# A change to a kernel

A Trainium2 kernel in raw Bass. Each change is traced through the code before it is run; then its result is given, and at the end why.

## The inputs

The reference program's inputs, by name, type and shape:

~~~text
x: float32 [32, 32, 256]
cond_2048: float32 [32, 256]
L0_cond_W_ih: float32 [256, 768]
L0_cond_W_hh: float32 [256, 768]
L0_cond_b_ih: float32 [768]
L0_cond_b_hh: float32 [768]
L1_cond_coupling: float32 [256, 256]
L1_cond_bias: float32 [256]
~~~

## The kernel

This version passes the check below.

~~~python
from contextlib import ExitStack
import concourse.bass as bass
from concourse import mybir
P = 128
B = 32
HALVES = 2
W = HALVES * B
WSCALE = 256.0
UNROLL = 7
XFIRST = 3
DT = 0.01
HALF = 0.5 * DT
EPS = 0.08
ALPHA = 0.7
BETA = 0.8
CLAMP = 20.0
X = HALF * EPS * BETA
GAM = DT * EPS / 6.0
E_SHARE = 1 + 2 * (1 - X) + 2 * (1 - X + X * X) + (1 - 2 * X + 2 * X**2 - 2 * X**3)
P_OF_P0 = 1.0 - GAM * E_SHARE * BETA
P_CONST = GAM * E_SHARE * ALPHA
P_OF_Q = [GAM * (1 - 2 * X + 2 * X**2 - 2 * X**3), GAM * (2 - 2 * X + 2 * X**2), GAM * (2 - 2 * X), GAM]
STEP = [HALF, HALF, DT, DT / 6.0]
UNIT = [WSCALE / s for s in STEP]
SHIFT = [0.0, 1.0, 1.0, 2.0 / 3.0]
BASE_OF_E = [0.0, -HALF * HALF * EPS, -DT * HALF * EPS * (1 - X), -DT * DT * EPS / 6 * (1 - X + X * X)]
BASE_OF_P0 = [UNIT[s] * (-STEP[s] - BETA * BASE_OF_E[s]) for s in range(4)]
BASE_CONST = [UNIT[s] * ALPHA * BASE_OF_E[s] for s in range(4)]
BASE_OF_Q = [
    [],
    [UNIT[1] * (1 - HALF * HALF * EPS)],
    [UNIT[2] * (1 + DT * HALF * EPS * X), UNIT[2] * -DT * HALF * EPS],
    [UNIT[3] * (-1 / 3 - DT * DT * EPS / 6 * X * X), UNIT[3] * (1 / 3 + DT * DT * EPS / 6 * X),
     UNIT[3] * (2 / 3 - DT * DT * EPS / 6)],
]
SELF = [1 + HALF, SHIFT[1] + HALF, SHIFT[2] + DT, SHIFT[3] + 1 / 3 + DT / 6]
def build(nc, x_in, cond_in, wih_in, whh_in, biases_in, coup_in, fbias_in, out):
    f32 = mybir.dt.float32
    f16 = mybir.dt.float16
    ALU = mybir.AluOpType
    ACT = mybir.ActivationFunctionType
    T = x_in.shape[1]
    N3 = wih_in.shape[2]
    ND = coup_in.shape[2]
    ctx = ExitStack()
    with ctx:
        def sb(name, shape, dt=f32):
            return ctx.enter_context(nc.sbuf_tensor(name, shape, dt))
        def pb(name):
            return ctx.enter_context(nc.psum_tensor(name, [P, 512], f32))
        def sem(name):
            return ctx.enter_context(nc.semaphore(name))
        x = sb("x", [P, T * W])
        xhl = sb("xhl", [P, T * 2 * W], f16)
        outb = sb("outb", [P, T * W])
        wih = sb("wih", [P, 2, N3])
        whh = sb("whh", [P, 2, N3])
        coup = sb("coup", [P, 2, ND])
        fbias = sb("fbias", [P, HALVES])
        brow = sb("brow", [P, N3])
        wih1, wih2 = sb("wih1", [P, 2, N3], f16), sb("wih2", [P, 2, N3], f16)
        whh1, whh2 = sb("whh1", [P, 2, N3], f16), sb("whh2", [P, 2, N3], f16)
        cp1, cp2 = sb("cp1", [P, 2, ND], f16), sb("cp2", [P, 2, ND], f16)
        bsp = sb("bsp", [P, N3], f16)
        pick_both, pick_ih, pick_hh = sb("pick_both", [P, B], f16), sb("pick_ih", [P, B], f16), sb("pick_hh", [P, B], f16)
        h, h1, h2 = sb("h", [P, W]), sb("h1", [P, W], f16), sb("h2", [P, W], f16)
        tr, tz, z, n = sb("tr", [P, W]), sb("tz", [P, W]), sb("z", [P, W]), sb("n", [P, W])
        rh, npre, dhn, zd = sb("rh", [P, W]), sb("npre", [P, W]), sb("dhn", [P, W]), sb("zd", [P, W])
        qraw = sb("qraw", [P, W])
        q = [sb(f"q{s}", [P, W]) for s in range(4)]
        p0, praw = sb("p0", [P, W]), sb("praw", [P, W])
        t1, t2 = sb("t1", [P, W], f16), sb("t2", [P, W], f16)
        sq, cub = sb("sq", [P, W]), sb("cub", [P, W])
        xb, drive = sb("xb", [P, W]), sb("drive", [P, W])
        sdrive, sdrive1 = sb("sdrive", [P, W]), sb("sdrive1", [P, W])
        sp0 = {s: sb(f"sp0_{s}", [P, W]) for s in (2, 3)}
        sq0 = {s: sb(f"sq0_{s}", [P, W]) for s in (2, 3)}
        base = [[sb(f"base{s}_{r}", [P, W]) for r in range(s + 1)] for s in range(4)]
        pq0 = sb("pq0", [P, W])
        pacc0 = sb("pacc0", [P, W])
        pacc = [sb(f"pacc_{r}", [P, W]) for r in range(3)]
        ps_first, ps_other = pb("ps_c_first"), pb("ps_c_other")
        ps_c = [ps_first, ps_other, ps_other, ps_other]
        ps_r, ps_z, ps_h, ps_i = pb("ps_r"), pb("ps_z"), pb("ps_h"), pb("ps_i")
        t32, q_act = pb("t32")[:, 0:W], pb("q_act")[:, 0:W]
        ld_x0, ld_x, ld_coup, ld_b, ld_state, ld_fb = (sem(k) for k in (
            "ld_x0", "ld_x", "ld_coup", "ld_b", "ld_state", "ld_fb"))
        ld_wih, ld_whh = [sem(f"ld_wih{k}") for k in range(2)], [sem(f"ld_whh{k}") for k in range(2)]
        brow_zero, picks, picks0, tables = sem("brow_zero"), sem("picks"), sem("picks0"), sem("tables")
        hi_x0, hi_wih, hi_whh, hi_coup, hi_b, hi_h = (sem(k) for k in ("hi_x0", "hi_wih", "hi_whh", "hi_coup", "hi_b", "hi_h"))
        lo_x0, lo_wih, lo_whh, lo_coup, lo_b, lo_h = (sem(k) for k in ("lo_x0", "lo_wih", "lo_whh", "lo_coup", "lo_b", "lo_h"))
        g_rz, g_h, g_r, g_rh, g_np, g_n, g_d, g_z, g_zd, g_hn, g_h1, g_xb, g_dr = (
            sem("g0_" + k) for k in ("rz", "h", "r", "rh", "np", "n", "d", "z", "zd", "hn", "h1", "xb", "dr"))
        rh_ready, h2_ready, qraw_ready, p0_ready, seed0_ready = (
            sem(k) for k in ("rh_ready", "h2_ready", "qraw_ready", "p0_ready", "seed0_ready"))
        sdrive_ready = sem("sdrive_ready")
        qact_ready = [sem(f"qact_ready{s}") for s in range(4)]
        seed_ready = [seed0_ready] + [sem(f"seed_ready{s}") for s in range(1, 4)]
        ps_c_open = sem("ps_c_open")
        tr_ready, zpre_ready, tz_ready, z_ready, m_ready, npre_ready, n_ready, dhn_ready, zd_ready, h_ready = (
            sem(k) for k in ("tr_ready", "zpre_ready", "tz_ready", "z_ready", "m_ready", "npre_ready", "n_ready", "dhn_ready",
                             "zd_ready", "h_ready"))
        h1_ready, sdrive0_ready = sem("h1_ready"), sem("sdrive0_ready")
        xlo_ready, xb_ready, drive_ready, xh_ready = (sem(k) for k in ("xlo_ready", "xb_ready", "drive_ready", "xh_ready"))
        sdrive1_ready = sem("sdrive1_ready")
        q_ready = [sem(f"q_ready{s}") for s in range(4)]
        t1_ready = [sem(f"t1_ready{s}") for s in range(4)]
        t32_ready = [sem(f"t32_ready{s}") for s in range(4)]
        t2_ready = [sem(f"t2_ready{s}") for s in range(4)]
        c_ready = [sem(f"c_ready{s}") for s in range(4)]
        sq_ready = [sem(f"sq_ready{s}") for s in range(4)]
        cub_ready = [sem(f"cub_ready{s}") for s in range(4)]
        sp0_ready = {s: sem(f"sp0_ready{s}") for s in (2, 3)}
        sq0_ready = {s: sem(f"sq0_ready{s}") for s in (2, 3)}
        base_ready = [[sem(f"base_ready{s}_{r}") for r in range(s + 1)] for s in range(4)]
        pq0_ready = sem("pq0_ready")
        pacc_ready = [sem(f"pacc_ready{r}") for r in range(3)]
        praw_ready = sem("praw_ready")
        out_ready, stored = sem("out_ready"), sem("stored")
        def at(t, width):
            return bass.ds(t * width, width)
        def xs(t):
            return x[:, at(t, W)]
        def xhi(t):
            return xhl[:, bass.ds(t * 2 * W, W)]
        def xlo(t):
            return xhl[:, bass.ds(t * 2 * W + W, W)]
        def loop(eng, body):
            start = T - 2 - (T - 3) // UNROLL * UNROLL
            for i in range(1, start):
                body(i)
            with eng.Fori(0, (T - 2 - start) // UNROLL) as r:
                i = eng.snap(r * UNROLL + start)
                for j in range(UNROLL):
                    body(i + j)
            body(T - 2, before_last_gru=True)
            body(T - 1, last_gru=True)
            body(T, last=True)
        block = ctx.enter_context(nc.Block())
        @block.sync
        def _(sp):
            sp.dma_start(h[:, :], cond_in).then_inc(ld_state, 16)
            for k in range(2):
                sp.dma_start(wih[:, k, :], wih_in[:, k, :]).then_inc(ld_wih[k], 16)
            for k in range(2):
                sp.dma_start(whh[:, k, :], whh_in[:, k, :]).then_inc(ld_whh[k], 16)
            sp.dma_start(coup[:, :, :], coup_in).then_inc(ld_coup, 16)
            sp.dma_start(x[:, XFIRST * W :], x_in[:, XFIRST:, :].rearrange("p t w -> p (t w)")).then_inc(ld_x, 16)
            def body(k):
                sp.wait_ge(out_ready, k)
                sp.dma_start(out[bass.ds(k - 1, 1), :, :].rearrange("o p w -> p (o w)"), outb[:, at(k - 1, W)]).then_inc(stored, 16)
            with sp.Fori(1, T + 1) as k:
                body(k)
            sp.wait_ge(stored, 16 * T)
        @block.gpsimd
        def _(pool):
            pool.memset(brow[:, :], 0.0).then_inc(brow_zero, 1)
            pool.memset(pick_both[:, :], 1.0).then_inc(picks, 1)
            pool.memset(pick_ih[:, :], 0.0).then_inc(picks0, 1)
            pool.memset(pick_hh[:, :], 0.0).then_inc(picks0, 1)
            pool.wait_ge(picks0, 2)
            for r in (0, 64):
                pool.memset(pick_ih[r : r + 32, :], 1.0).then_inc(picks, 1)
                pool.memset(pick_hh[r + 32 : r + 64, :], 1.0).then_inc(picks, 1)
            pool.wait_ge(g_h1, 1)
            pool.tensor_tensor(h2[:, :], h[:, :], h1[:, :], ALU.subtract).then_inc(h2_ready, 1)
            def body(i, before_last_gru=False, last_gru=False, last=False):
                first = isinstance(i, int) and i == 1
                pool.tensor_tensor(outb[:, at(i - 1, W)], xs(i - 1), h[:, :], ALU.add).then_inc(xh_ready, 1)
                for s in (2, 3):
                    pool.wait_ge(sp0_ready[s], i)
                    pool.tensor_tensor(base[s][0][:, :], sp0[s][:, :], sdrive[:, :], ALU.add).then_inc(base_ready[s][0], 1)
                    pool.wait_ge(sq0_ready[s], i)
                    pool.wait_ge(base_ready[s][0], i)
                    pool.tensor_tensor(base[s][1][:, :], sq0[s][:, :], base[s][0][:, :], ALU.add).then_inc(base_ready[s][1], 1)
                    if s == 2 and not first:
                        prev = outb[:, at(i - 2, W)]
                        pool.tensor_tensor(prev, prev, q[0][:, :], ALU.add).then_inc(out_ready, 1)
                if last:
                    return
                pool.wait_ge(pq0_ready, i)
                pool.tensor_tensor(pacc[0][:, :], pacc0[:, :], pq0[:, :], ALU.add).then_inc(pacc_ready[0], 1)
                pool.wait_ge(n_ready, i)
                pool.tensor_tensor(dhn[:, :], h[:, :], n[:, :], ALU.subtract).then_inc(dhn_ready, 1)
                pool.wait_ge(dhn_ready, i)
                pool.wait_ge(z_ready, i)
                pool.tensor_tensor(zd[:, :], z[:, :], dhn[:, :], ALU.mult).then_inc(zd_ready, 1)
                pool.wait_ge(zd_ready, i)
                pool.tensor_tensor(h[:, :], n[:, :], zd[:, :], ALU.add).then_inc(h_ready, 1)
                pool.wait_ge(h_ready, i)
                pool.wait_ge(xb_ready, i)
                pool.tensor_tensor(drive[:, :], xb[:, :], h[:, :], ALU.add).then_inc(drive_ready, 1)
                if not (before_last_gru or last_gru):
                    pool.tensor_tensor(xlo(i + 2), xs(i + 2), xhi(i + 2), ALU.subtract).then_inc(xlo_ready, 1)
                if not last_gru:
                    pool.wait_ge(h1_ready, i)
                    pool.tensor_tensor(h2[:, :], h[:, :], h1[:, :], ALU.subtract).then_inc(h2_ready, 1)
            loop(pool, body)
            pool.wait_ge(q_ready[0], T + 1)
            pool.wait_ge(xh_ready, T)
            pool.tensor_tensor(outb[:, at(T - 1, W)], outb[:, at(T - 1, W)], q[0][:, :], ALU.add).then_inc(out_ready, 1)
        @block.tensor
        def _(pe):
            r_cols, z_cols, n_cols = 0, HALVES, 2 * HALVES
            def mm(ps, half, w, k, tile, mov, start):
                return pe.matmul(ps[:, half * B : (half + 1) * B], w[:, k, tile * P : (tile + 1) * P], mov,
                                 start=start, stop=True, skip_group_check=True)
            def x_part(ps, first_tile, t, pick):
                for half in range(HALVES):
                    tile = first_tile + half
                    pe.matmul(ps[:, half * B : (half + 1) * B], bsp[:, tile * P : (tile + 1) * P], pick[:, :],
                              start=half == 0, stop=True, skip_group_check=True)
                    for k in range(2):
                        xk = [xhl[:, bass.ds(t * 2 * W + part * W + k * B, B)] for part in range(2)]
                        mm(ps, half, wih1, k, tile, xk[0], False)
                        mm(ps, half, wih2, k, tile, xk[0], False)
                        last = mm(ps, half, wih1, k, tile, xk[1], False)
                return last
            def hn_bias():
                for half in range(HALVES):
                    tile = n_cols + half
                    last = pe.matmul(ps_h[:, half * B : (half + 1) * B], bsp[:, tile * P : (tile + 1) * P], pick_hh[:, :],
                                     start=half == 0, stop=True, skip_group_check=True)
                return last
            def h_part(ps, first_tile, parts=(1, 2)):
                for part in parts:
                    for half in range(HALVES):
                        tile = first_tile + half
                        for k in range(2):
                            if part == 1:
                                mm(ps, half, whh1, k, tile, h1[:, k * B : (k + 1) * B], False)
                                last = mm(ps, half, whh2, k, tile, h1[:, k * B : (k + 1) * B], False)
                            else:
                                last = mm(ps, half, whh1, k, tile, h2[:, k * B : (k + 1) * B], False)
                return last
            pe.wait_ge(picks, 5)
            pe.wait_ge(lo_b, 1)
            for ps in (ps_first, ps_other):
                for half in range(HALVES):
                    pe.matmul(ps[:, half * B : (half + 1) * B], bsp[:, 0:P], pick_both[:, :], start=half == 0, stop=True,
                              skip_group_check=True).then_inc(ps_c_open, 1)
            pe.wait_ge(lo_x0, 1)
            pe.wait_ge(lo_wih, 2)
            x_part(ps_r, r_cols, 0, pick_both)
            x_part(ps_i, n_cols, 0, pick_ih)
            x_part(ps_z, z_cols, 0, pick_both)
            hn_bias()
            pe.wait_ge(lo_whh, 2)
            pe.wait_ge(lo_h, 1)
            h_part(ps_r, r_cols)
            h_part(ps_z, z_cols).then_inc(g_rz, 1)
            h_part(ps_h, n_cols).then_inc(g_h, 1)
            pe.wait_ge(g_z, 1)
            x_part(ps_r, r_cols, 1, pick_both)
            x_part(ps_z, z_cols, 1, pick_both)
            pe.wait_ge(g_np, 1)
            x_part(ps_i, n_cols, 1, pick_ih)
            hn_bias()
            pe.wait_ge(h2_ready, 1)
            h_part(ps_r, r_cols)
            h_part(ps_h, n_cols).then_inc(rh_ready, 1)
            def coupling_hi(ps):
                for half in range(HALVES):
                    for k in range(2):
                        tk = t1[:, k * B : (k + 1) * B]
                        mm(ps, half, cp1, k, half, tk, False)
                        mm(ps, half, cp2, k, half, tk, False)
            def coupling_lo(ps):
                for half in range(HALVES):
                    for k in range(2):
                        last = mm(ps, half, cp1, k, half, t2[:, k * B : (k + 1) * B], False)
                return last
            pe.wait_ge(lo_coup, 1)
            def body(i, before_last_gru=False, last_gru=False, last=False):
                first = isinstance(i, int) and i == 1
                for s in range(4):
                    pe.wait_ge(seed_ready[s], i)
                    pe.wait_ge(t1_ready[s], i)
                    coupling_hi(ps_c[s])
                    pe.wait_ge(t2_ready[s], i)
                    coupling_lo(ps_c[s]).then_inc(c_ready[s], 1)
                    if last:
                        continue
                    if s == 0:
                        h_part(ps_z, z_cols).then_inc(zpre_ready, 1)
                        if not last_gru:
                            pe.wait_ge(tr_ready, i)
                            if not first:
                                pe.wait_ge(xlo_ready, i - 1)
                            x_part(ps_r, r_cols, i + 1, pick_both)
                    if last_gru:
                        continue
                    if s == 1:
                        pe.wait_ge(tz_ready, i)
                        x_part(ps_z, z_cols, i + 1, pick_both)
                    if s == 2:
                        pe.wait_ge(npre_ready, i)
                        x_part(ps_i, n_cols, i + 1, pick_ih)
                        hn_bias()
                    if s == 3:
                        pe.wait_ge(h1_ready, i)
                        h_part(ps_r, r_cols, (1,))
                        h_part(ps_h, n_cols, (1,))
                        pe.wait_ge(h2_ready, i + 1)
                        h_part(ps_r, r_cols, (2,))
                        h_part(ps_h, n_cols, (2,)).then_inc(rh_ready, 1)
            loop(pe, body)
        @block.scalar
        def _(act):
            act.dma_start(x[:, 0 : XFIRST * W], x_in[:, 0:XFIRST, :].rearrange("p t w -> p (t w)")).then_inc(ld_x0, 16)
            act.wait_ge(brow_zero, 1)
            act.dma_start(brow[0:P:32, :], biases_in).then_inc(ld_b, 16)
            act.dma_start(fbias[:, :], fbias_in).then_inc(ld_fb, 16)
            def affine(out_, in_, scale, shift=0.0):
                return act.activation(out_, in_, ACT.Copy, scale=scale, bias=shift)
            def x_and_bias(t):
                for k in range(HALVES):
                    last = act.activation(xb[:, k * B : (k + 1) * B], x[:, bass.ds(t * W + k * B, B)], ACT.Identity,
                                          bias=fbias[:, k : k + 1])
                return last
            act.wait_ge(picks, 1)
            act.activation(tr[:, 0:B], pick_both[:, :], ACT.Tanh).then_inc(tables, 1)
            act.wait_ge(ld_state, 16)
            affine(h1[:, :], h[:, :], 1.0).then_inc(hi_h, 1)
            act.wait_ge(ld_x0, 16)
            xv = x[:, 0 : XFIRST * W].rearrange("p (t w) -> p t w", w=W)
            xhlv = xhl[:, 0 : XFIRST * 2 * W].rearrange("p (t a w) -> p t a w", a=2, w=W)
            affine(xhlv[:, :, 0, :], xv, 1.0).then_inc(hi_x0, 1)
            act.wait_ge(ld_b, 16)
            affine(bsp[:, :], brow[:, :], WSCALE).then_inc(hi_b, 1)
            for k in range(2):
                act.wait_ge(ld_wih[k], 16)
                affine(wih1[:, k, :], wih[:, k, :], WSCALE).then_inc(hi_wih, 1)
            for k in range(2):
                act.wait_ge(ld_whh[k], 16)
                affine(whh1[:, k, :], whh[:, k, :], WSCALE).then_inc(hi_whh, 1)
            act.wait_ge(ld_coup, 16)
            affine(cp1[:, :, :], coup[:, :, :], WSCALE).then_inc(hi_coup, 1)
            act.wait_ge(ld_fb, 16)
            x_and_bias(0).then_inc(g_xb, 1)
            act.wait_ge(g_rz, 1)
            act.activation(tr[:, :], ps_r[:, 0:W], ACT.Tanh, scale=0.5 / WSCALE).then_inc(g_r, 1)
            act.activation(tz[:, :], ps_z[:, 0:W], ACT.Tanh, scale=0.5 / WSCALE).then_inc(g_r, 1)
            act.wait_ge(g_r, 2)
            affine(z[:, :], tz[:, :], 0.5, 0.5).then_inc(g_z, 1)
            act.wait_ge(g_np, 1)
            act.activation(n[:, :], npre[:, :], ACT.Tanh, scale=1.0 / WSCALE).then_inc(g_n, 1)
            act.wait_ge(g_hn, 1)
            affine(h1[:, :], h[:, :], 1.0).then_inc(g_h1, 1)
            act.wait_ge(g_dr, 1)
            affine(sdrive[:, :], drive[:, :], WSCALE).then_inc(sdrive_ready, 1)
            affine(sdrive1[:, :], drive[:, :], WSCALE, BASE_CONST[1]).then_inc(sdrive_ready, 1)
            def body(i, before_last_gru=False, last_gru=False, last=False):
                first = isinstance(i, int) and i == 1
                for s in range(4):
                    act.wait_ge(qact_ready[s], i)
                    act.activation(t1[:, :], q_act, ACT.Tanh).then_inc(t1_ready[s], 1)
                    act.activation(t32, q_act, ACT.Tanh).then_inc(t32_ready[s], 1)
                    if s == 0:
                        act.wait_ge(q_ready[0], i)
                    act.activation(sq[:, :], q_act if s else q[0][:, :], ACT.Square,
                                   scale=(STEP[s] / 3) ** 0.5).then_inc(sq_ready[s], 1)
                    if s == 0:
                        if not last:
                            act.wait_ge(rh_ready, i)
                            act.activation(tr[:, :], ps_r[:, 0:W], ACT.Tanh, scale=0.5 / WSCALE).then_inc(tr_ready, 1)
                        act.wait_ge(p0_ready, i)
                        for r in (2, 3):
                            affine(sp0[r][:, :], p0[:, :], BASE_OF_P0[r], BASE_CONST[r]).then_inc(sp0_ready[r], 1)
                            affine(sq0[r][:, :], q[0][:, :], BASE_OF_Q[r][0]).then_inc(sq0_ready[r], 1)
                    if last:
                        continue
                    if s == 1:
                        affine(pacc0[:, :], p0[:, :], P_OF_P0, P_CONST)
                        affine(pq0[:, :], q[0][:, :], P_OF_Q[0]).then_inc(pq0_ready, 1)
                        act.wait_ge(zpre_ready, i)
                        act.activation(tz[:, :], ps_z[:, 0:W], ACT.Tanh, scale=0.5 / WSCALE).then_inc(tz_ready, 1)
                        act.wait_ge(tz_ready, i)
                        affine(z[:, :], tz[:, :], 0.5, 0.5).then_inc(z_ready, 1)
                        act.wait_ge(npre_ready, i)
                        act.activation(n[:, :], npre[:, :], ACT.Tanh, scale=1.0 / WSCALE).then_inc(n_ready, 1)
                    if s == 2:
                        if first:
                            act.wait_ge(ld_x, 16)
                        if not (before_last_gru or last_gru):
                            affine(xhi(i + 2), xs(i + 2), 1.0)
                        x_and_bias(i).then_inc(xb_ready, 1)
                    if s == 3:
                        if not last_gru:
                            act.wait_ge(h_ready, i)
                            affine(h1[:, :], h[:, :], 1.0).then_inc(h1_ready, 1)
                        act.wait_ge(drive_ready, i)
                        affine(sdrive[:, :], drive[:, :], WSCALE).then_inc(sdrive0_ready, 1)
                        affine(sdrive1[:, :], drive[:, :], WSCALE, BASE_CONST[1]).then_inc(sdrive1_ready, 1)
            loop(act, body)
        @block.vector
        def _(dve):
            def stt(out_, in0, scalar, in1, op0=ALU.mult, op1=ALU.add):
                return dve.scalar_tensor_tensor(out_, in0, scalar, in1, op0, op1)
            def clip(out_, in_):
                return dve.tensor_scalar(out_, in_, CLAMP, -CLAMP, ALU.min, ALU.max)
            def seed_0():
                return stt(ps_c[0][:, 0:W], p0[:, :], BASE_OF_P0[0], sdrive[:, :])
            dve.wait_ge(ld_state, 16)
            dve.tensor_copy(q_act, h[:, :]).then_inc(qact_ready[0], 1)
            dve.tensor_copy(qraw[:, :], h[:, :]).then_inc(qraw_ready, 1)
            dve.tensor_copy(p0[:, :], h[:, :]).then_inc(p0_ready, 1)
            dve.wait_ge(hi_h, 1)
            dve.tensor_tensor(h2[:, :], h[:, :], h1[:, :], ALU.subtract).then_inc(lo_h, 1)
            dve.wait_ge(hi_x0, 1)
            xv = x[:, 0 : XFIRST * W].rearrange("p (t w) -> p t w", w=W)
            xhlv = xhl[:, 0 : XFIRST * 2 * W].rearrange("p (t a w) -> p t a w", a=2, w=W)
            dve.tensor_tensor(xhlv[:, :, 1, :], xv, xhlv[:, :, 0, :], ALU.subtract).then_inc(lo_x0, 1)
            dve.wait_ge(hi_b, 1)
            stt(bsp[64:128, :], brow[64:128, :], WSCALE, bsp[64:128, :], op1=ALU.subtract).then_inc(lo_b, 1)
            for k in range(2):
                dve.wait_ge(hi_wih, k + 1)
                stt(wih2[:, k, :], wih[:, k, :], WSCALE, wih1[:, k, :], op1=ALU.subtract).then_inc(lo_wih, 1)
            for k in range(2):
                dve.wait_ge(hi_whh, k + 1)
                stt(whh2[:, k, :], whh[:, k, :], WSCALE, whh1[:, k, :], op1=ALU.subtract).then_inc(lo_whh, 1)
            dve.wait_ge(hi_coup, 1)
            stt(cp2[:, :, :], coup[:, :, :], WSCALE, cp1[:, :, :], op1=ALU.subtract).then_inc(lo_coup, 1)
            dve.wait_ge(g_h, 1)
            dve.wait_ge(g_r, 2)
            stt(rh[:, :], tr[:, :], 1.0, ps_h[:, 0:W], ALU.add, ALU.mult).then_inc(g_rh, 1)
            dve.wait_ge(g_rh, 1)
            stt(npre[:, :], rh[:, :], 0.5, ps_i[:, 0:W]).then_inc(g_np, 1)
            dve.wait_ge(g_n, 1)
            dve.tensor_tensor(dhn[:, :], h[:, :], n[:, :], ALU.subtract).then_inc(g_d, 1)
            dve.wait_ge(g_d, 1)
            dve.wait_ge(g_z, 1)
            dve.tensor_tensor(zd[:, :], z[:, :], dhn[:, :], ALU.mult).then_inc(g_zd, 1)
            dve.wait_ge(g_zd, 1)
            dve.tensor_tensor(h[:, :], n[:, :], zd[:, :], ALU.add).then_inc(g_hn, 1)
            dve.wait_ge(g_hn, 1)
            dve.wait_ge(g_xb, 1)
            dve.tensor_tensor(drive[:, :], xb[:, :], h[:, :], ALU.add).then_inc(g_dr, 1)
            dve.wait_ge(sdrive_ready, 2)
            dve.wait_ge(ps_c_open, 4)
            seed_0().then_inc(seed0_ready, 1)
            def base_term(s, r, i):
                dve.wait_ge(base_ready[s][r], i)
                return stt(base[s][r + 1][:, :], q[r][:, :], BASE_OF_Q[s][r], base[s][r][:, :]).then_inc(base_ready[s][r + 1], 1)
            def tanh_rest(s, i):
                dve.wait_ge(t32_ready[s], i)
                dve.tensor_tensor(t2[:, :], t32[:, :], t1[:, :], ALU.subtract).then_inc(t2_ready[s], 1)
            def advance(s, i, dst, dst_ready, act_ready):
                dve.wait_ge(c_ready[s], i)
                dve.wait_ge(cub_ready[s], i)
                stt(q_act, ps_c[s][:, 0:W], STEP[s] / WSCALE, cub[:, :], op1=ALU.subtract).then_inc(act_ready, 1)
                stt(dst[:, :], ps_c[s][:, 0:W], STEP[s] / WSCALE, cub[:, :], op1=ALU.subtract).then_inc(dst_ready, 1)
            def cube(s, i):
                dve.wait_ge(sq_ready[s], i)
                dve.wait_ge(q_ready[s], i)
                stt(cub[:, :], sq[:, :], SELF[s], q[s][:, :], ALU.subtract, ALU.mult).then_inc(cub_ready[s], 1)
            def seed(s, i):
                dve.wait_ge(q_ready[s], i)
                dve.wait_ge(base_ready[s][s], i)
                stt(ps_c[s][:, 0:W], q[s][:, :], -SHIFT[s] * UNIT[s], base[s][s][:, :]).then_inc(seed_ready[s], 1)
            def body(i, before_last_gru=False, last_gru=False, last=False):
                first = isinstance(i, int) and i == 1
                dve.wait_ge(qraw_ready, i)
                if first:
                    dve.tensor_copy(q[0][:, :], qraw[:, :]).then_inc(q_ready[0], 1)
                else:
                    clip(q[0][:, :], qraw[:, :]).then_inc(q_ready[0], 1)
                tanh_rest(0, i)
                if not first:
                    dve.wait_ge(sdrive1_ready, i - 1)
                stt(base[1][0][:, :], p0[:, :], BASE_OF_P0[1], sdrive1[:, :]).then_inc(base_ready[1][0], 1)
                cube(0, i)
                base_term(1, 0, i)
                advance(0, i, q[1], q_ready[1], qact_ready[1])
                if not last:
                    dve.wait_ge(tr_ready, i)
                    stt(rh[:, :], tr[:, :], 1.0, ps_h[:, 0:W], ALU.add, ALU.mult).then_inc(m_ready, 1)
                seed(1, i)
                tanh_rest(1, i)
                cube(1, i)
                if not last:
                    dve.wait_ge(m_ready, i)
                    stt(npre[:, :], rh[:, :], 0.5, ps_i[:, 0:W]).then_inc(npre_ready, 1)
                base_term(2, 1, i)
                advance(1, i, q[2], q_ready[2], qact_ready[2])
                base_term(3, 1, i)
                seed(2, i)
                tanh_rest(2, i)
                cube(2, i)
                base_term(3, 2, i)
                if not last:
                    dve.wait_ge(pacc_ready[0], i)
                    stt(pacc[1][:, :], q[1][:, :], P_OF_Q[1], pacc[0][:, :]).then_inc(pacc_ready[1], 1)
                advance(2, i, q[3], q_ready[3], qact_ready[3])
                if not last:
                    dve.wait_ge(pacc_ready[1], i)
                    stt(pacc[2][:, :], q[2][:, :], P_OF_Q[2], pacc[1][:, :]).then_inc(pacc_ready[2], 1)
                seed(3, i)
                tanh_rest(3, i)
                if not last:
                    dve.wait_ge(pacc_ready[2], i)
                    stt(praw[:, :], q[3][:, :], P_OF_Q[3], pacc[2][:, :]).then_inc(praw_ready, 1)
                cube(3, i)
                if not last:
                    dve.wait_ge(praw_ready, i)
                    clip(p0[:, :], praw[:, :]).then_inc(p0_ready, 1)
                advance(3, i, qraw, qraw_ready, qact_ready[0])
                if not last:
                    dve.wait_ge(p0_ready, i + 1)
                    dve.wait_ge(sdrive0_ready, i)
                    seed_0().then_inc(seed0_ready, 1)
            loop(dve, body)
            dve.wait_ge(qraw_ready, T + 1)
            dve.wait_ge(out_ready, T - 1)
            clip(q[0][:, :], qraw[:, :]).then_inc(q_ready[0], 1)
def kernel(x, cond_2048, L0_cond_W_ih, L0_cond_W_hh, L0_cond_b_ih, L0_cond_b_hh, L1_cond_coupling, L1_cond_bias):
    import concourse.bacc as bacc
    import numpy as np
    from concourse.bass_utils import run_bass_kernel_spmd
    def features_first(a):
        a = np.asarray(a)
        return np.ascontiguousarray(np.moveaxis(a.reshape(HALVES, P, *a.shape[1:]), 0, 1))
    x, cond = np.asarray(x), np.asarray(cond_2048)
    nb, T, D = x.shape
    xt = features_first(x.transpose(2, 1, 0))
    arrays = {
        "x": np.ascontiguousarray(xt.transpose(0, 2, 1, 3)).reshape(P, T, W),
        "cond": features_first(cond.T).reshape(P, W),
        "wih": features_first(L0_cond_W_ih),
        "whh": features_first(L0_cond_W_hh),
        "biases": np.stack([L0_cond_b_ih, L0_cond_b_hh] * 2),
        "coup": features_first(np.asarray(L1_cond_coupling).T),
        "fbias": features_first(L1_cond_bias).reshape(P, HALVES),
    }
    nc = bacc.Bacc("TRN2", target_bir_lowering=False, num_devices=1)
    args = [nc.dram_tensor(k + "_dram", a.shape, mybir.dt.from_np(a.dtype), kind="ExternalInput").ap() for k, a in arrays.items()]
    out = nc.dram_tensor("out_dram", (T, P, W), mybir.dt.from_np(np.dtype("float32")), kind="ExternalOutput").ap()
    build(nc, *args, out)
    got = run_bass_kernel_spmd(nc, [{k + "_dram": a for k, a in arrays.items()}], core_ids=[0]).results[0]["out_dram"]
    return np.ascontiguousarray(np.asarray(got).reshape(T, P, HALVES, nb).transpose(3, 0, 2, 1)).reshape(nb, T, D)
~~~

## The check

Each version is built for the chip and then run in the instruction-level simulator with its race detector on. The run must end, and the outputs must be finite and agree with the reference within bounds. A version can fail by a data race, a semaphore race, a deadlock, NaN or inf, wrong values, a read of memory that it has not written, or a refusal by the build. The simulator fills memory that was never written with NaN and refuses most reads of bytes that still belong to an earlier tile.

## Change 1, to the kernel above

~~~diff
--- before.py
+++ after.py
@@ -164,8 +164,13 @@
                 pool.memset(pick_hh[r + 32 : r + 64, :], 1.0).then_inc(picks, 1)
             pool.wait_ge(g_h1, 1)
             pool.tensor_tensor(h2[:, :], h[:, :], h1[:, :], ALU.subtract).then_inc(h2_ready, 1)
+            def add_q0(i):
+                step = outb[:, at(i - 2, W)]
+                pool.tensor_tensor(step, step, q[0][:, :], ALU.add).then_inc(out_ready, 1)
             def body(i, before_last_gru=False, last_gru=False, last=False):
                 first = isinstance(i, int) and i == 1
+                if not (first or last_gru or last):
+                    pool.tensor_tensor(xlo(i + 1), xs(i + 1), xhi(i + 1), ALU.subtract).then_inc(xlo_ready, 1)
                 pool.tensor_tensor(outb[:, at(i - 1, W)], xs(i - 1), h[:, :], ALU.add).then_inc(xh_ready, 1)
                 for s in (2, 3):
                     pool.wait_ge(sp0_ready[s], i)
@@ -173,10 +178,8 @@
                     pool.wait_ge(sq0_ready[s], i)
                     pool.wait_ge(base_ready[s][0], i)
                     pool.tensor_tensor(base[s][1][:, :], sq0[s][:, :], base[s][0][:, :], ALU.add).then_inc(base_ready[s][1], 1)
-                    if s == 2 and not first:
-                        prev = outb[:, at(i - 2, W)]
-                        pool.tensor_tensor(prev, prev, q[0][:, :], ALU.add).then_inc(out_ready, 1)
                 if last:
+                    add_q0(i)
                     return
                 pool.wait_ge(pq0_ready, i)
                 pool.tensor_tensor(pacc[0][:, :], pacc0[:, :], pq0[:, :], ALU.add).then_inc(pacc_ready[0], 1)
@@ -190,8 +193,8 @@
                 pool.wait_ge(h_ready, i)
                 pool.wait_ge(xb_ready, i)
                 pool.tensor_tensor(drive[:, :], xb[:, :], h[:, :], ALU.add).then_inc(drive_ready, 1)
-                if not (before_last_gru or last_gru):
-                    pool.tensor_tensor(xlo(i + 2), xs(i + 2), xhi(i + 2), ALU.subtract).then_inc(xlo_ready, 1)
+                if not first:
+                    add_q0(i)
                 if not last_gru:
                     pool.wait_ge(h1_ready, i)
                     pool.tensor_tensor(h2[:, :], h[:, :], h1[:, :], ALU.subtract).then_inc(h2_ready, 1)
@@ -464,6 +467,10 @@
                 if first:
                     dve.tensor_copy(q[0][:, :], qraw[:, :]).then_inc(q_ready[0], 1)
                 else:
+                    if last:
+                        dve.wait_ge(out_ready, T - 2)
+                    else:
+                        dve.wait_ge(h2_ready, i)
                     clip(q[0][:, :], qraw[:, :]).then_inc(q_ready[0], 1)
                 tanh_rest(0, i)
                 if not first:
~~~

### Trace

1. The diff, hunk by hunk.
 - Hunk 1 (pool): adds `add_q0(i)`, which adds `q[0]` into `outb[:, at(i - 2, W)]` and increments `out_ready`. It also adds, at the top of `body`, `xlo(i + 1)` from `xs(i + 1)` and `xhi(i + 1)`, incrementing `xlo_ready` unless `first`, `last_gru` or `last`.
 - Hunk 2 (pool): drops the add of `q[0]` after `base[2][1]`; in the last body calls `add_q0(i)` after both `s` trips.
 - Hunk 3 (pool): drops `xlo(i + 2)` after `drive`; calls `add_q0(i)` there unless `first`.
 - Hunk 4 (vector): before `clip(q[0], qraw)`, waits `out_ready >= T - 2` in the last body, else `h2_ready >= i`.

2. Which columns does `xlo` now cover? Before, bodies 1..T-3 wrote `xlo(i + 2)`, columns 3..T-1. Now bodies 2..T-2 write `xlo(i + 1)`, columns 3..T-1. Columns 0..2 come from `lo_x0`. The coverage is identical, with T-3 increments in both.

3. Does PE's count still hold? PE waits `xlo_ready >= i - 1` in body i and reads column i+1. Body 2 of the pool gives count 1 for column 3; body i gives i-1 for column i+1; body T-2 gives T-3 for column T-1. PE in body T-1 skips this block. Each count matches its column.

4. Is `xhi(i + 1)` written before the pool reads it at the top of body i? ACT writes it in body i-1 at s = 2: `affine(xhi(i + 2), xs(i + 2), 1.0)`, followed on the same queue by `x_and_bias(i).then_inc(xb_ready, 1)`. The pool waited `xb_ready >= i - 1` in body i-1, before `drive`. For i = 2, that is `xb_ready >= 1` in body 1. ACT's queue is strict FIFO by the Trainium skill's page on PSUM, so the later increment covers the earlier write. For i = T-2, `xhi(T - 1)` comes from body T-3, which is neither special body. The read of `xs(3)` needs `ld_x`; ACT waited for it in body 1 before its `xb_ready` increment, so the same wait carries it.

5. Could the later `xlo` make a cycle? Its position is after body i-1's `h2`, and it has no wait of its own. PE first needs it in body i, s = 0; to reach that point PE has already passed `pe.wait_ge(h2_ready, i)` in body i-1. The pool reaches `xlo` directly after that `h2`, so no cycle appears.

6. `add_q0(i)` reads `q[0]`. Does it read the value of body i? DVE writes it with `q_ready[0]` reaching i. ACT waits `q_ready[0] >= i`, then issues `sq0[2]`, whose increment the pool awaits through `sq0_ready[2] >= i` in the `s` loop. That wait remains in every body and precedes both new call sites. The value is right for column i-2, as before.

7. Can DVE overwrite `q[0]` in body i+1 before the later `add_q0(i)` has read it? Formerly `pacc_ready[0]` followed the add in pool order and DVE awaited it. The add now comes after `pacc`, so that wait no longer covers it. The new line in DVE's body i+1 is `dve.wait_ge(h2_ready, i + 1)`, in that body's own numbering. Increments of `h2_ready`: one in the prologue, then one per body 1..T-2. Value i+1 is the `h2` of body i.
 - That `h2` follows `add_q0(i)` in the pool. Consecutive Pool instructions are no barrier between cores, the Trainium skill's GPSIMD reference warns, but each core finishes its share of one instruction before the next, and an instruction completes only when all eight cores have finished. Both operations span all 128 partitions, so `h2` complete means every core is past `add_q0(i)`.

8. Numbers for step 7. DVE body 2 waits for 2: prologue plus body 1. Body 3 waits for 3: body 2's `h2`, behind `add_q0(2)`. Body T-1 waits for T-1: 1 + (T-2), behind `add_q0(T - 2)`. Body T could not use `h2_ready`, since body T-1 makes no `h2`; it waits `out_ready >= T - 2`. Bodies 2..T-1 make T-2 increments, the last from `add_q0(T - 1)`, which is exactly the needed read.

9. The end: `add_q0(T)` gives T-1, which DVE's closing `dve.wait_ge(out_ready, T - 1)` needs before the final clip. The pool's closing add gives T. Sync's k-th wait concerns column k-1, and `add_q0(k + 1)` is the k-th increment. Only the pool increments `out_ready`, in one order, so no other increment can meet these waits.

10. Does DVE's new wait at the top of body i close a circle? `h2` of body i-1 needs `h1_ready >= i - 1`: ACT's s = 3 after `qact_ready[3]`, then `h_ready`. `h_ready` needs `n_ready` and `z_ready`, from body i-1's `npre` and `zpre`. Before `h2` the pool also needs `xb_ready >= i - 1`, from ACT's s = 2. All come from DVE work in body i-1. ACT's block on `q_ready[0] >= i` lies in body i, after `h1` was issued. No edge leads back.

11. The same question for body T: `add_q0(T - 1)` needs `drive` of body T-1, thus `h_ready` and `xb_ready` of T-1; ACT still makes `xb` under `last_gru`. Nothing in body T is needed.

12. `outb` column i-2 was written by the pool at the top of body i-1. Each core reads and writes its own partitions, and body i-1's own-semaphore waits, such as `dhn_ready >= i - 1`, lie between and follow it in order. In body T the column is T-2, written in body T-1, also separated. The top-of-body write goes to column i-1, a different one. No byte is shared with a pending store, since sync stores a column only after its add.

13. Operands: the pool reads SBUF only (`outb`, `q[0]`, `x`, `xhl`), and the same shapes were used before. Slices with `i - 2` and `i + 1` on a snapped index keep the earlier forms; lowest column is 0 at i = 2, highest `xlo` is T-1. No space grows. `first` is false inside the register loop; only body 1, unrolled, relies on it, as other lines already do.

14. Weighing: every moved access has a wait or a same-core order behind it, and counts agree at both ends. The riskiest is the later read of `q[0]` against DVE's next clip; `dve.wait_ge(h2_ready, i)` closes it, with `out_ready` T-2 for the last body. The forecast is a pass.

Verdict before the run: it passes the check (chance of passing: 93 in 100).

### Result

The version passed the check.

## Why change 1 passed

A near version failed with a data race:

~~~text
RaceCondition: Single-core race (core 0)
WRITE(q0) without proper synchronization with prior op READ(q0) which is Pool instruction #37, but this WRITE is only synchronized with Pool instructions through #36.
Prior Instruction I-184 :  PL TensorTensor out=[dt.float32@outb_set:R[Pool_tmp_189][[2048, 128], [1, 64]]] in=[dt.float32@outb_set:R[Pool_tmp_189][[2048, 128], [1, 64]], dt.float32@q0_set:[[64, 128], [1, 64]]] op=AluOpType.add  update:S[out_ready]++1
[cut]
~~~

From that version to this one:

~~~diff
--- before.py
+++ after.py
@@ -468,4 +468,8 @@
                     dve.tensor_copy(q[0][:, :], qraw[:, :]).then_inc(q_ready[0], 1)
                 else:
+                    if last:
+                        dve.wait_ge(out_ready, T - 2)
+                    else:
+                        dve.wait_ge(h2_ready, i)
                     clip(q[0][:, :], qraw[:, :]).then_inc(q_ready[0], 1)
                 tanh_rest(0, i)
~~~

The most exposed spot is the later read of `q[0]` in `add_q0(i)`, against the vector engine's clip into `q[0]` in its next body. In the kernel before the change, the add preceded `pacc[0]` in Pool order, and the vector engine's wait on `pacc_ready[0]` covered it. Now the add follows `drive`, and `drive` is the last Pool step that the vector engine inherits without a new line, through `drive_ready` and `sdrive0_ready`.

The near version shows exactly that gap. Its clip had only the wait on `qraw_ready`, which does not cover the add, and the message reports a write of q0 synchronized "only ... through #36" while the read, the add that updates `out_ready`, is #37. That #36 is `drive` and the writer the clip is likely; the message names neither. The differing lines add `dve.wait_ge(h2_ready, i)`. The prologue gives one increment and bodies 1 to T-2 one each, so value i is body i-1's `h2`, issued after `add_q0(i - 1)`. Body T-1 makes no `h2`, so the last body uses `out_ready >= T - 2`, the count after `add_q0(T - 1)`.

The deciding rule comes from the message: a write needs a wait that covers every earlier read of the same bytes by another engine. That a completed Pool instruction covers the one before it rests on the GPSIMD page of the Trainium skill: each core finishes its share before the next, and completion needs all eight.

The trace in hindsight. The forecast was right. Step 7 decided it: it noticed that `pacc_ready[0]` no longer covers the read and closed the gap with `h2_ready`. Step 8 checked the counts at both ends, and they recount: body 2 waits for 2, body T-1 for T-1, and bodies 2 to T-1 give T-2 `out_ready` increments. The `xlo` columns 3 to T-1 and their T-3 increments also recount. The simulator's pass settles the doubts about a cycle in steps 5, 10 and 11 for the simulator; a chip was not run. No step rested on left-out lines.

To carry over. When a read is moved later on its engine, find which increment the next writer of that buffer actually waits for, and check that it now comes after the read, in the last trip too where the usual increment may not exist.
